# A change to a kernel

A Trainium2 kernel in raw Bass. Each change is traced through the code before it is run; then its result is given, and at the end why.

## The inputs

From the reference program:

~~~python
kernel_name = 'mk_xattn_ffn_d2_seqx_r8_58e187'
~~~

The reference program's inputs, by name, type and shape:

~~~text
x: float32 [32, 64, 256]
ctx_1024: float32 [32, 64, 128]
L0_xattn_Wq: float32 [256, 256]
L0_xattn_bq: float32 [256]
L0_xattn_Wk: float32 [128, 256]
L0_xattn_bk: float32 [256]
L0_xattn_Wv: float32 [128, 256]
L0_xattn_bv: float32 [256]
L0_xattn_Wkv_dca: float32 [128, 512]
L0_xattn_bkv_dca: float32 [512]
L0_xattn_qn_w: float32 [16]
L0_xattn_qn_b: float32 [16]
L0_xattn_kn_w: float32 [16]
L0_xattn_kn_b: float32 [16]
L0_xattn_kn_dca_w: float32 [16]
L0_xattn_kn_dca_b: float32 [16]
L0_xattn_Wo: float32 [256, 256]
L0_xattn_bo: float32 [256]
L0_ffn_gate_w: float32 [256, 768]
L0_ffn_up_w: float32 [256, 768]
L0_ffn_down_w: float32 [768, 256]
L0_ffn_gate_scale: float32 [768]
L0_ffn_up_scale: float32 [768]
L0_ffn_down_scale: float32 [256]
L1_xattn_Wq: float32 [256, 2048]
L1_xattn_Wk: float32 [128, 2048]
L1_xattn_Wv: float32 [128, 2048]
L1_xattn_Wo: float32 [2048, 256]
L1_xattn_gq: float32 [128]
L1_xattn_gk: float32 [128]
L1_ffn_w_gating: float32 [2, 256, 1024]
L1_ffn_w_linear: float32 [1024, 256]
~~~

## The kernel

This version passes the check below. Parts that the changes do not touch are left out, as marked.

~~~python
from contextlib import ExitStack
import numpy as np
import concourse.bass as bass
from concourse import mybir
F32 = mybir.dt.float32
F32R = mybir.dt.float32r
BF16 = mybir.dt.bfloat16
U32 = mybir.dt.uint32
U16 = mybir.dt.uint16
ALU = mybir.AluOpType
ACT = mybir.ActivationFunctionType
AX = mybir.AxisListType
P = 128
B, S, D, CD = 32, 64, 256, 128
ROWS = B * S
NT = ROWS // P
KD = D // P
PER = P // S
H = 16
LN_EPS = 1e-5
HD0 = D // H
DCA = 16
MAIN = S - DCA
QK_EPS = 1e-6
SCALE0 = HD0 ** -0.5
PAD = 32
GRP = P // PAD
NCH = H // GRP
I0 = 768
J0 = I0 // P
GT = 4
GR = GT * P
NG = NT // GT
EARLY = {3: (0,), 4: (1,), 5: (2, 3)}
DH = 128
RMS_EPS = 1e-5
SCALE1 = DH ** -0.5
HS = 2
HC = 2 * HS
NP = NT // 2
NS = H // HS
I1 = 1024
J1 = I1 // P
W0_COLS = KD * 2 * I0 + J0 * D
W1_COLS = KD * H * DH + H * DH
W2_COLS = KD * 2 * I1 + J1 * D
W_CHUNK = 256
W0_CHUNKS = W0_COLS // W_CHUNK
W_PIECE = 1024
W_PIECES = W1_COLS // W_PIECE
NU = NP * NS
E4M3_LEAST = 2.0 ** -6
RSQRT_MAGIC = float(0x5F3759DF)
def after(eng, sem, count):
    if isinstance(count, int) and count <= 0:
        return
    eng.wait_ge(sem, count)
def run_steps(eng, first, loop_first, loop_last, last, unroll, step):
    for i in range(first, loop_first):
        step(i, i % unroll)
    with eng.Fori(loop_first, loop_last - unroll + 1, unroll) as reg:
        for k in range(unroll):
            step(reg + k, (loop_first + k) % unroll)
    for i in range(loop_last, last):
        step(i, i % unroll)
def run_units(eng, step, pair):
    def one_pair(p, pp):
        for s in range(NS):
            if s == 1:
                pair(p, pp)
            step(p, NS * p + s, s, pp)
    one_pair(0, 0)
    with eng.Fori(1, NP - 2, 2) as p:
        for n in range(2):
            one_pair(p + n, 1 - n)
    one_pair(NP - 1, 1)
    for s in range(4):
        step(NP, NU + s, s, 0)
def run_groups(eng, steps, first, step):
    for g in range(first, 1):
        for j in range(steps):
            step(g, j, j % 2)
    with eng.Fori(1, NG - 1, 1) as g:
        for j in range(steps):
            step(g, j, j % 2)
    for j in range(steps):
        step(NG - 1, j, j % 2)
def live(i, n):
    return not isinstance(i, int) or 0 <= i < n
def build(nc, A, out):
    x_dram = A["x"].rearrange("b s d -> (b s) d").rearrange("(t p) d -> p t d", p=P)
    out_dram = out.rearrange("b s d -> (b s) d").rearrange("(t p) d -> p t d", p=P)
    ctx_rows = A["ctx_1024"].rearrange("b s d -> (b s) d")
    ctx_dram = ctx_rows.rearrange("(t p) d -> t p d", p=P)
    root = ExitStack()
    with root:
        def sb(stack, name, shape, dt=F32):
            return stack.enter_context(nc.sbuf_tensor(name, shape, dt))
        def sem(name):
            return root.enter_context(nc.semaphore(name))
        bank = [root.enter_context(nc.psum_tensor(f"bank{k}", [P, 512], F32)) for k in range(8)]
        x_sb = sb(root, "x_sb", [P, NT, D])
        ident = sb(root, "ident", [P, P])
        ones_col = sb(root, "ones_col", [P, 1])
        three_half = sb(root, "three_half", [P, 1])
        row_stats = sb(root, "row_stats", [P, NT, 2])
        row_bn = sb(root, "row_bn", [P, NT, 6])
        row_rstd = sb(root, "row_rstd", [P, NT, 1])
        row_u = sb(root, "row_u", [P, NT])
        row_v = sb(root, "row_v", [P, NT])
        rnd = sb(root, "rnd", [P, 2, W_CHUNK])
        gate_sc = sb(root, "gate_sc", [P, J0])
        up_sc = sb(root, "up_sc", [P, J0])
        down_sc = sb(root, "down_sc", [P, D])
        gq_gk = sb(root, "gq_gk", [P, 2])
        w2 = sb(root, "w2", [P, W2_COLS], BF16)
        w2_gu = w2[:, 0:KD * 2 * I1].rearrange("p (k s n) -> p k s n", k=KD, s=2)
        w2_down = w2[:, KD * 2 * I1:W2_COLS].rearrange("p (j n) -> p j n", j=J1)
        sr = ExitStack()
        w0_raw = sb(sr, "w0_raw", [P, W0_COLS])
        wraw = sb(sr, "wraw", [P, 2 * D + 2 * D + KD * D])
        sr.close()
        w1_hi = sb(root, "w1_hi", [P, W1_COLS], F32R)
        w1_lo = sb(root, "w1_lo", [P, W1_COLS], F32R)
        w1_q = [w[:, 0:KD * H * DH].rearrange("p (k n) -> p k n", k=KD) for w in (w1_hi, w1_lo)]
        w1_k = [w[:, KD * H * DH:W1_COLS] for w in (w1_hi, w1_lo)]
        s0 = ExitStack()
        w0 = sb(s0, "w0", [P, W0_COLS], F32R)
        w0_gu = w0[:, 0:KD * 2 * I0].rearrange("p (k s n) -> p k s n", k=KD, s=2)
        w0_down = w0[:, KD * 2 * I0:W0_COLS].rearrange("p (j n) -> p j n", j=J0)
        s0.close()
        m_lo = sb(root, "m_lo", [P, H, D], F32R)
# ... lines 133 to 290 left out
        GUESS_N, NEWT_N, AFF_N = 4, 12, 4
        LN_N = 1 + GUESS_N
        BIAS_DMAS = 4 + PER * (4 + 2 + 4)
        RS_N = 6 + GUESS_N + NEWT_N
        def clip_u(n):
            return min(n, NU) if isinstance(n, int) else n
        def clip(n):
            return min(n, NT) if isinstance(n, int) else n
        def newton_steps(eng, done, base, y, half, tmp, first=0, last=NEWT_N):
            for n in range(first, last, 4):
                if n:
                    eng.wait_ge(done, base + n)
                eng.tensor_tensor(tmp, y, y, ALU.mult).then_inc(done, 1)
                eng.wait_ge(done, base + n + 1)
                eng.tensor_tensor(tmp, tmp, half, ALU.mult).then_inc(done, 1)
                eng.wait_ge(done, base + n + 2)
                eng.tensor_tensor(tmp, three_half[:, :].to_broadcast(tmp.shape), tmp, ALU.subtract).then_inc(done, 1)
                eng.wait_ge(done, base + n + 3)
                eng.tensor_tensor(y, y, tmp, ALU.mult).then_inc(done, 1)
        def first_guess(eng, done, base, half, var_sum, scale, eps, y):
            eng.tensor_scalar(half, var_sum, scale * 0.5, eps * 0.5, ALU.mult, ALU.add).then_inc(done, 1)
            eng.tensor_scalar(y, var_sum, scale, eps, ALU.mult, ALU.add).then_inc(done, 1)
            eng.wait_ge(done, base + 2)
            eng.tensor_scalar(y.bitcast(U32), y.bitcast(U32), 1, None, ALU.logical_shift_right).then_inc(done, 1)
            eng.wait_ge(done, base + 3)
            eng.tensor_scalar(y.bitcast(U32), y.bitcast(U32), -1.0, RSQRT_MAGIC, ALU.mult, ALU.add).then_inc(done, 1)
        def weights_in(eng, g, j):
            u, chunks = J0 * g + j, W_PIECE // W_CHUNK
            if isinstance(g, int):
                if u % chunks == 0:
                    eng.wait_ge(piece_in[u // chunks], 2 * 16)
            elif j == 0:
                for s in piece_in[J0 // chunks + 1:]:
                    eng.wait_ge(s, 2 * 16)
        def e4m3_magic(eng, done, base, w, magic, power=None):
            if power is None:
                power, bits, exponent = magic, U32, 0x7F800000
            else:
                bits, exponent = U16, 0x7F80
            eng.tensor_scalar(power.bitcast(bits), w.bitcast(bits), exponent, None, ALU.bitwise_and).then_inc(done, 1)
            eng.wait_ge(done, base + 1)
            eng.tensor_scalar(magic, power, E4M3_LEAST, 1.5 * 2.0 ** 20, ALU.max, ALU.mult).then_inc(done, 1)
        def row_guess(dve, call, phase, t0, n):
            tiles = bass.ds(t0, n)
            even, odd = row_bn[:, tiles, 1:3], row_bn[:, tiles, 4:6]
            base = RS_N * call
            dve.wait_ge(row_steps, NT * phase + t0 + n)
            after(dve, rs, base)
            u, v, mean, var = row_u[:, 0:n], row_v[:, 0:n], row_stats[:, tiles, 0], row_stats[:, tiles, 1]
            dve.tensor_tensor(u, even[:, :, 0], odd[:, :, 0], ALU.add).then_inc(rs, 1)
            dve.tensor_tensor(v, even[:, :, 0], odd[:, :, 0], ALU.subtract).then_inc(rs, 1)
            dve.tensor_tensor(var, even[:, :, 1], odd[:, :, 1], ALU.add).then_inc(rs, 1)
            dve.wait_ge(rs, base + 3)
            dve.tensor_scalar(mean, u, 0.5, None, ALU.mult).then_inc(rs, 1)
            dve.tensor_tensor(v, v, v, ALU.mult).then_inc(rs, 1)
            dve.wait_ge(rs, base + 5)
            dve.scalar_tensor_tensor(var, v, D / 4, var, ALU.mult, ALU.add).then_inc(rs, 1)
            dve.wait_ge(rs, base + 6)
            first_guess(dve, rs, base + 6, u, var, 1.0 / D, LN_EPS, row_rstd[:, tiles, 0])
        def row_newton(dve, call, t0, n, first=0, last=NEWT_N):
            base = RS_N * call + 6 + GUESS_N
            dve.wait_ge(rs, base + first)
            newton_steps(dve, rs, base, row_rstd[:, bass.ds(t0, n), 0], row_u[:, 0:n], row_v[:, 0:n], first, last)
            dve.wait_ge(rs, base + last)
        def row_rstd_of(dve, call, phase, t0, n):
            row_guess(dve, call, phase, t0, n)
            row_newton(dve, call, t0, n)
        @block.sync
        def _(sp):
# ... lines 360 to 370 left out
            def bias(dst, src):
                nonlocal n
                sp.dma_start(dst, src).then_inc(bias_in, 16)
                n += 1
# ... lines 375 to 392 left out
            for s, name in enumerate(("L0_ffn_gate_w", "L0_ffn_up_w")):
                sp.dma_start(w0_raw[:, 0:KD * 2 * I0].rearrange("p (k s n) -> p k s n", k=KD, s=2)[:, :, s, :],
                             A[name].rearrange("(k p) n -> p k n", p=P)).then_inc(w0_in, 16)
            sp.dma_start(w0_raw[:, KD * 2 * I0:W0_COLS].rearrange("p (j n) -> p j n", j=J0),
                         A["L0_ffn_down_w"].rearrange("(j p) n -> p j n", p=P)).then_inc(w0_in, 16)
            sp.dma_start(gate_sc[:, :], A["L0_ffn_gate_scale"].rearrange("(j p) -> p j", p=P),
# ... lines 399 to 402 left out
            def step(i, k):
                t = i + 1
                if live(t, NT) and live(t - 2, NT):
                    sp.wait_ge(xT_done, t - 1)
                    sp.dma_start(a_ctx[:, (k + 1) % 2, :], ctx_dram[t]).then_inc(ctx_in[(k + 1) % 2], 16)
# ... lines 408 to 410 left out
            gu = [A["L1_ffn_w_gating"][s][k * P:(k + 1) * P, :] for k in range(KD) for s in range(2)]
            down = A["L1_ffn_w_linear"].rearrange("(j p) n -> p j n", p=P)
            for piece in range(W_PIECES):
                cols = slice(piece * W_PIECE, (piece + 1) * W_PIECE)
# ... lines 415 to 418 left out
                else:
                    js = slice((piece - 2 * KD) * J1 // 2, (piece - 2 * KD + 1) * J1 // 2)
                    sp.dma_start(w2_raw[:, cols].rearrange("p (j n) -> p j n", n=D), down[:, js, :]).then_inc(piece_in[piece], 16)
            sp.wait_ge(w1_lo_ready, H * DH // W_CHUNK)
            sp.dma_start(wv_raw, A["L1_xattn_Wv"].rearrange("p (h n) -> p h n", h=H)).then_inc(wvo_in, 16)
# ... lines 424 to 430 left out
            def load(p, pp):
                rows = ctx_rows[p * 2 * P:(p + 1) * 2 * P, :].rearrange("(a r) d -> r a d", a=2)
                sp.dma_start(c_ctx[:, pp, :, :], rows).then_inc(c_ctx_in[pp], 16)
# ... lines 434 to 445 left out
        def _(pool):
# ... lines 447 to 498 left out
            def step(g, j, par):
                u = J0 * g + j
                cols = bass.ds(u * W_CHUNK, W_CHUNK)
                pool.wait_ge(w2_magic, 2 * (u + 1))
                pool.tensor_tensor(w2_raw[:, cols], w2_raw[:, cols], rnd[:, par, :], ALU.add).then_inc(w2_added, 1)
                pool.wait_ge(w2_added, u + 1)
                pool.tensor_tensor(w2[:, cols], w2_raw[:, cols], rnd[:, par, :], ALU.subtract).then_inc(w2_ready, 1)
                pool.wait_ge(hid_hi_ready, u + 1)
                pool.tensor_tensor(hid_lo[:, par, :], hid[:, par, :], hid_hi[:, par, :].bitcast(F32), ALU.subtract).then_inc(hid_lo_ready, 1)
            run_groups(pool, J0, 0, step)
            pool.wait_ge(m_lo_ready, H // 2)
            pool.memset(p_blk[:], 0.0).then_inc(blk_zero, 1)
            def step(p, i, s, pp):
                par = s % 2
                u = i - 2
                if live(u, NU):
                    pool.wait_ge(p_shifted, u + 1)
                    pool.wait_ge(newton1, NEWT_N * i)
                    pool.tensor_tensor(pr[:, par, :, :], pr[:, par, :, :],
                                       rstd1[:, 1 - par, HC:2 * HC].unsqueeze(2).to_broadcast([P, HC, S]), ALU.mult).then_inc(p_scaled, 1)
                if live(i, NU + 1):
                    pool.wait_ge(guess1, GUESS_N * (i + 1))
                    newton_steps(pool, newton1, NEWT_N * i, rstd1[:, par, :], half1[:, :], tmp1[:, :])
            def pair(p, pp):
                pool.wait_ge(ctx_hi_ready, p + 1)
                pool.tensor_tensor(c_ctx_lo[:, pp, :, :], c_ctx[:, pp, :, :], c_ctx_hi[:, pp, :, :].bitcast(F32), ALU.subtract).then_inc(ctx_split, 1)
            run_units(pool, step, pair)
            def rounded(t, k):
                pool.wait_ge(d_magic, 2 * (t + 1))
                pool.tensor_tensor(d_xhat[:, k, :], d_xhat[:, k, :], d_rnd[:, k, :], ALU.add).then_inc(d_rounded, 1)
                pool.wait_ge(d_rounded, t + 1)
                pool.tensor_tensor(d_xhat[:, k, :], d_xhat[:, k, :], d_rnd[:, k, :], ALU.subtract).then_inc(d_xhat_ready, 1)
            for t in range(GT):
                rounded(t, t % 2)
            def hidden8(u, par):
                pool.wait_ge(hid_added, u + 1)
                after(pool, d_down_done, u - 1)
                pool.tensor_tensor(hid8[:, par, :], hid_r[:, par, :], h_rnd[:, par, :], ALU.subtract).then_inc(hid8_ready, 1)
            def step(g, j, par):
                u = J1 * g + j
                if j < GT and live(g + 1, NG):
                    rounded(GT * (g + 1) + j, j % 2)
                if live(u - 1, NG * J1):
                    hidden8(u - 1, 1 - par)
# ... lines 543 to 545 left out
        def _(dve):
# ... lines 547 to 550 left out
            def centre(base, views, sums):
                n = len(views)
                for view, total in zip(views, sums):
                    dve.tensor_reduce(total, view, AX.X, ALU.add).then_inc(centred, 1)
                dve.wait_ge(centred, base + n)
                dve.tensor_scalar(qk_mean[:, :], qk_mean[:, :], 1.0 / HD0, None, ALU.mult).then_inc(centred, 1)
                if n > 1:
                    dve.tensor_scalar(qk_half[:, :], qk_half[:, :], 1.0 / HD0, None, ALU.mult).then_inc(centred, 1)
                dve.wait_ge(centred, base + n + (2 if n > 1 else 1))
                for view, total in zip(views, sums):
                    dve.tensor_tensor(view, view, total.unsqueeze(2).to_broadcast(view.shape), ALU.subtract).then_inc(centred, 1)
# ... lines 562 to 576 left out
            def normalised(t, k):
                after(dve, xT_done, t - 1)
                dve.tensor_scalar(a_xhat[:, k, :], x_sb[:, t, :], row_stats[:, t, 0:1], row_rstd[:, t, :],
                                  ALU.subtract, ALU.mult).then_inc(xhat_ready, 1)
            normalised(0, 0)
            def step(i, k):
# ... lines 583 to 601 left out
                if live(t, NT):
# ... lines 603 to 606 left out
                    for seg, (lo, hi) in enumerate(((0, MAIN), (MAIN, S))):
                        for cp in range(2):
                            keys = bank[0][:, D:D + P].rearrange("p (b s) -> p b s", b=PER)[:, :, lo:hi]
                            dve.tensor_tensor(a_cT_lo[:, nxt, seg, :, cp, lo:hi], keys,
                                              a_cT_hi[:, nxt, seg, :, cp, lo:hi].bitcast(F32), ALU.subtract).then_inc(xT_lo_ready, 1)
                if isinstance(i, int) and i == A_FIRST:
                    dve.wait_ge(x_in, 16)
                    for r in range(GT, NT):
# ... lines 615 to 621 left out
                c = i
                if live(c, W0_CHUNKS):
                    if isinstance(i, int) and c == 0:
                        dve.wait_ge(w0_in, 3 * 16)
                    after(dve, w0_steps, 2 * (c - 1))
                    e4m3_magic(dve, magic_steps, 2 * c, w0_raw[:, bass.ds(c * W_CHUNK, W_CHUNK)], rnd[:, par, :])
                if live(t, NT):
                    dve.wait_ge(sum_ready, 2 * t + 2)
                    after(dve, prob_ready, 2 * (t - 1))
                    dve.reciprocal(sinv[:, nxt, :, :], ssum[:, :, :]).then_inc(inv_ready, 1)
                t = i + 1
                if live(t, NT):
                    if isinstance(i, int) and t == 0:
                        dve.wait_ge(bias_in, BIAS_DMAS * 16)
                        centre(3 * 2 + 2, [bqk[:, :, :].rearrange("p s (h d) -> p (s h) d", d=HD0)], [qk_mean[:, :]])
                        dve.wait_ge(centred, 3 * 2 + 2 + 3)
                    dve.wait_ge(qk_done, t + 1)
                    after(dve, scaled, t)
                    after(dve, sq_ready, t)
                    dve.tensor_tensor(qk_cent[:, :, :].rearrange("p h d -> p (h d)"), bank[1][:, :],
                                      bqk[:, :, :].rearrange("p s n -> p (s n)"), ALU.add).then_inc(cent_ready, 1)
                t = i
                if live(t, NT):
                    dve.wait_ge(v_done, t + 1)
                    after(dve, o_done, t - 1)
                    for b in range(PER):
                        for odd in range(2):
                            half = slice(odd * S, (odd + 1) * S)
                            place = v_blk[half, par, b, :, odd * HD0:(odd + 1) * HD0]
                            src = bank[2][half, b * D:(b + 1) * D].rearrange("p (r two d) -> p two r d", two=2, d=HD0)[:, odd]
                            bsrc = bv[half, :].rearrange("p (r two d) -> p two r d", two=2, d=HD0)[:, odd]
                            dve.tensor_tensor(place, src, bsrc, ALU.add).then_inc(v_ready, 1)
                if live(i + 2, NT):
                    normalised(i + 2, par)
                t = i + 1
                if live(t, NT):
                    base = LN_N * t
                    dve.wait_ge(sq_ready, t + 1)
                    dve.tensor_reduce(qk_mean[:, :], qk_sq[:, :, :], AX.X, ALU.add).then_inc(ln_steps, 1)
                    dve.wait_ge(ln_steps, base + 1)
                    first_guess(dve, ln_steps, base + 1, qk_half[:, :], qk_mean[:, :], 1.0 / HD0, QK_EPS, qk_rstd[:, :])
                t = i - 2
                if live(t, NT):
                    dve.wait_ge(y_done, t + 1)
                    dve.wait_ge(x_biased, t + 1)
                    dve.tensor_tensor(x_sb[:, t, :], bank[7][:, 0:D], x_sb[:, t, :], ALU.add).then_inc(x_updated, 1)
                    dve.wait_ge(x_updated, t + 1)
                    dve.bn_stats(row_bn[:, t, :], x_sb[:, t, :]).then_inc(row_steps, 1)
                t = i
                if live(t, NT):
                    dve.wait_ge(s_group, GRP * (t + 1))
                    after(dve, shifted, 4 * t)
                    for c in range(2):
                        half = bank[5 + c][:, :].rearrange("p (h s) -> p h s", s=S)
                        hh = slice(c * H // 2, (c + 1) * H // 2)
                        dve.tensor_reduce(smax[:, 0, hh], half[:, :, 0:MAIN], AX.X, ALU.max).then_inc(max_ready, 1)
                        dve.tensor_reduce(smax[:, 1, hh], half[:, :, MAIN:S], AX.X, ALU.max).then_inc(max_ready, 1)
                if isinstance(i, int) and i == NT:
                    row_rstd_of(dve, 2, 1, 0, NT - GT)
            run_steps(dve, A_FIRST, A_LOOP0, A_LOOP1, A_LAST, 2, step)
            dve.wait_ge(sc_in, 3 * 16)
            def transposed(t, k):
                after(dve, fT_done, t - 1)
                dve.tensor_scalar(f_xhat[:, k, :], x_sb[:, t, :], row_stats[:, t, 0:1], row_rstd[:, t, :],
                                  ALU.subtract, ALU.mult).then_inc(f_xhat_ready, 1)
            def transposed_lo(t, k):
                dve.wait_ge(fT_hi, t + 1)
                cols = bass.ds(t * P, P)
                dve.tensor_tensor(xT_lo[:, :, cols], bank[6 + k][:, 0:D].rearrange("p (k n) -> p k n", k=KD),
                                  xT_hi[:, :, cols].bitcast(F32), ALU.subtract).then_inc(fT_lo, 1)
            def xhat(t, k, to):
                dve.tensor_scalar(to[:, k, :], x_sb[:, t, :], row_stats[:, t, 0:1], row_rstd[:, t, :],
                                  ALU.subtract, ALU.mult).then_inc(c_xhat_ready, 1)
            def xhat_lo(t, k):
                dve.wait_ge(cxT_hi, t + 1)
                cols = bass.ds(t * P, P)
                dve.tensor_tensor(xT_lo[:, :, cols], bank[6 + k][:, 0:D].rearrange("p (k n) -> p k n", k=KD),
                                  xT_hi[:, :, cols].bitcast(F32), ALU.subtract).then_inc(cxT_lo, 1)
            for t in range(GT):
                transposed(t, t % 2)
                transposed_lo(t, t % 2)
            row_rstd_of(dve, 3, 1, NT - GT, GT)
            def step(g, j, par):
                u = J0 * g + j
                t = GT * (g + 1) + j
                more = j < GT and live(t, NT)
                if more:
                    transposed(t, j % 2)
                dve.wait_ge(up_done, u + 1)
                dve.wait_ge(silu_ready, u + 1)
                after(dve, hid_lo_ready, u - 1)
                dve.scalar_tensor_tensor(hid[:, par, :], bank[2 + par][:, :], up_sc[:, j:j + 1], silu[:, par, :],
                                         ALU.mult, ALU.mult).then_inc(hid_ready, 1)
                if more:
                    transposed_lo(t, j % 2)
                early = EARLY.get(j, ()) if live(g - 1, NG) else ()
                if j == 3 and early:
                    row_newton(dve, g + 3, GT * (g - 1), GT, 4)
                for r in early:
                    xhat(GT * (g - 1) + r, r % 2, f_next)
                cols = bass.ds(u * W_CHUNK, W_CHUNK)
                weights_in(dve, g, j)
                dve.wait_ge(w1_hi_ready, u + 1)
                dve.tensor_tensor(w1_lo[:, cols], w1_raw[:, cols], w1_hi[:, cols].bitcast(F32), ALU.subtract).then_inc(w1_lo_ready, 1)
                after(dve, w2_ready, u - 1)
                e4m3_magic(dve, w2_magic, 2 * u, w2_raw[:, cols], rnd[:, par, :])
                for r in early:
                    xhat_lo(GT * (g - 1) + r, r % 2)
                if j == 1 and live(g - 1, NG):
                    group_output(g - 1)
                if j == 2 and live(g - 1, NG):
                    row_guess(dve, g + 3, 2, GT * (g - 1), GT)
                    row_newton(dve, g + 3, GT * (g - 1), GT, 0, 4)
            def group_output(g):
                for b in range(2):
                    if b == 0:
                        dve.wait_ge(down_done, J0 * (g + 1))
                    after(dve, f_updated, GT * g + 2 * b)
                    two = bank[4 + b][:, :].rearrange("p (r n) -> p r n", r=2)
                    rows = x_sb[:, bass.ds(GT * g + 2 * b, 2), :]
                    dve.tensor_tensor(y_tmp[:, :, :], two, down_sc[:, :].unsqueeze(1).to_broadcast([P, 2, D]), ALU.mult).then_inc(f_scaled, 1)
                    dve.wait_ge(f_scaled, 2 * g + b + 1)
                    dve.tensor_tensor(rows, y_tmp[:, :, :], rows, ALU.add).then_inc(f_updated, 2)
                    dve.wait_ge(f_updated, GT * g + 2 * b + 2)
                    for r in range(2):
                        dve.bn_stats(row_bn[:, GT * g + 2 * b + r, :], x_sb[:, GT * g + 2 * b + r, :]).then_inc(row_steps, 1)
            run_groups(dve, J0, 0, step)
            group_output(NG - 1)
            row_rstd_of(dve, 7, 2, NT - GT, GT)
            for n in range(H // 2):
                dve.wait_ge(m_hi_ready, n + 1)
                dve.tensor_tensor(m_lo[:, 2 * n:2 * n + 2, :].rearrange("p h n -> p (h n)"), bank[1 + n % 2][:, :],
                                  m_hi[:, 2 * n:2 * n + 2, :].bitcast(F32).rearrange("p h n -> p (h n)"), ALU.subtract).then_inc(m_lo_ready, 1)
            dve.wait_ge(m_lo_ready, H // 2)
            dve.memset(sums[:, :, :], 1.0).then_inc(sums_set, 1)
            dve.wait_ge(sums_set, 1)
            dve.wait_ge(g_in, 2 * 16)
            dve.tensor_tensor(gk_q[:, :], gq_gk[:, 0:1], gq_gk[:, 1:2], ALU.mult).then_inc(g_ready, 1)
            for t in range(NT - GT, NT + 1):
                if t < NT:
                    xhat(t, t % 2, c_xhat)
                if t > NT - GT:
                    xhat_lo(t - 1, (t - 1) % 2)
            def ctx_lo(p, pp):
                dve.wait_ge(cT_hi, p + 1)
                dve.tensor_tensor(c_cT_lo[:, pp, :, :], bank[2][:, 0:2 * P].rearrange("p (a n) -> p a n", a=2),
                                  c_cT_hi[:, pp, :, :].bitcast(F32), ALU.subtract).then_inc(cT_lo, 1)
            ctx_lo(0, 0)
            dve.wait_ge(blk_zero, 1)
            def step(p, i, s, pp):
                par = s % 2
                u = i - 1
                if live(u, NU):
                    dve.wait_ge(newton1, NEWT_N * (u + 1))
                    after(dve, kT_done, u - 1)
                    dve.tensor_tensor(k_sc[:, 1 - par, :, :], k_bank[1 - par][:, :].rearrange("p (h n) -> p h n", n=DH),
                                      rstd1[:, 1 - par, 0:HC].unsqueeze(2).to_broadcast([P, HC, DH]), ALU.mult).then_inc(k_scaled, 1)
                if live(i, NU):
                    dve.wait_ge(k_sq_ready, i + 1)
                    dve.tensor_reduce(sums[:, par, 0:HC], k_sq[:, :, :], AX.X, ALU.add).then_inc(k_sum_ready, 1)
                if live(i, NU + 1):
                    dve.wait_ge(k_sum_ready, clip_u(i + 1))
                    after(dve, q_sum_ready, i)
                    after(dve, p_scaled, i - 2)
                    first_guess(dve, guess1, GUESS_N * i, half1[:, :], sums[:, par, :], 1.0 / DH, RMS_EPS, rstd1[:, par, :])
                if s == 4 and live(i - 5, NU):
                    output(p - 1)
                u = i - 2
                if live(u, NU):
                    dve.wait_ge(p_exp, u + 1)
                    dve.tensor_reduce(psums[:, :], pr[:, par, :, :], AX.X, ALU.add).then_inc(psum_ready, 1)
                u = i - 4
                if live(u, NU):
                    dve.wait_ge(z_hi_ready, u + 1)
                    dve.tensor_tensor(z_lo[:, :, :].rearrange("p h n -> p (h n)"), bank[5][:, :],
                                      z_hi[:, :, :].bitcast(F32).rearrange("p h n -> p (h n)"), ALU.subtract).then_inc(z_lo_ready, 1)
                u = i - 2
                if live(u, NU):
                    dve.wait_ge(psum_ready, u + 1)
                    dve.reciprocal(pinv[:, par, :], psums[:, :]).then_inc(pinv_ready, 1)
                    dve.wait_ge(pinv_ready, u + 1)
                    after(dve, pT_done, u - 1)
                    for b in range(PER):
                        q = slice(b * S, (b + 1) * S)
                        dve.tensor_tensor(p_blk[q, par, :, q], pr[q, par, :, :],
                                          pinv[q, par, :].unsqueeze(2).to_broadcast([S, HC, S]), ALU.mult).then_inc(p_ready, 1)
                u = i - 3
                if live(u, NU):
                    dve.wait_ge(pT_hi_ready, u + 1)
                    dve.tensor_tensor(pT_lo[:, :, :], bank[4][:, :].rearrange("p (c n) -> p c n", n=P),
                                      pT_hi[:, :, :].bitcast(F32), ALU.subtract).then_inc(pT_lo_ready, 1)
                if live(i, NU):
                    dve.wait_ge(sq_done, i + 1)
                    dve.tensor_copy(sums[:, 1 - par, HC:2 * HC], bank[3][:, HC * S:HC * S + HC]).then_inc(q_sum_ready, 1)
                u = i - 1
                s4 = bank[3][:, 0:HC * S].rearrange("p (h s) -> p h s", s=S)
                if live(u, NU):
                    dve.wait_ge(s_done, u + 1)
                    dve.tensor_reduce(pmax[:, :], s4, AX.X, ALU.max).then_inc(pmax_ready, 1)
                    dve.wait_ge(pmax_ready, u + 1)
                    after(dve, p_ready, 2 * (u - 1))
                    dve.tensor_tensor(pr[:, 1 - par, :, :], s4, pmax[:, :].unsqueeze(2).to_broadcast([P, HC, S]), ALU.subtract).then_inc(p_shifted, 1)
                if s == 5 and live(i + 3, NU):
                    ctx_lo(p + 1, 1 - pp)
            def output(p):
                dve.wait_ge(out_done, NS * (p + 1))
                tiles = bass.ds(2 * p, 2)
                dve.tensor_tensor(x_sb[:, tiles, :], bank[6][:, :].rearrange("p (a n) -> p a n", a=2), x_sb[:, tiles, :], ALU.add).then_inc(c_updated, 1)
                dve.wait_ge(c_updated, p + 1)
                for a in range(2):
                    dve.bn_stats(row_bn[:, 2 * p + a, :], x_sb[:, 2 * p + a, :]).then_inc(row_steps, 1)
            run_units(dve, step, lambda p, pp: None)
            row_rstd_of(dve, 8, 3, 0, NT - GT)
            output(NP - 1)
            def transposed8(t, k):
                after(dve, dT_done, t - 1)
                dve.tensor_scalar(d_xhat[:, k, :], x_sb[:, t, :], row_stats[:, t, 0:1], row_rstd[:, t, :],
                                  ALU.subtract, ALU.mult).then_inc(d_normed, 1)
                dve.wait_ge(d_normed, t + 1)
                e4m3_magic(dve, d_magic, 2 * t, d_xhat[:, k, :], d_rnd[:, k, :])
            for t in range(GT):
                transposed8(t, t % 2)
            row_rstd_of(dve, 9, 3, NT - GT, GT)
            def step(g, j, par):
                u = J1 * g + j
                if j < GT and live(g + 1, NG):
                    transposed8(GT * (g + 1) + j, j % 2)
                if live(u - 1, NG * J1):
                    hidden8(u - 1, 1 - par)
                if j == 2 and live(g - 1, NG):
                    group_output8(g - 1)
            def hidden8(u, par):
                dve.wait_ge(gelu_ready, u + 1)
                dve.tensor_tensor(hid_b[:, par, :], gelu_b[:, par, :], up_b[:, par, :], ALU.mult).then_inc(hid_b_ready, 1)
                dve.wait_ge(hid_b_ready, u + 1)
                after(dve, hid8_ready, u - 1)
                e4m3_magic(dve, h_magic, 2 * u, hid_b[:, par, :], h_rnd[:, par, :], h_pow[:, :])
                dve.wait_ge(h_magic, 2 * u + 2)
                dve.tensor_tensor(hid_r[:, par, :], hid_b[:, par, :], h_rnd[:, par, :], ALU.add).then_inc(hid_added, 1)
            def group_output8(g):
                for b in range(2):
                    if b == 0:
                        dve.wait_ge(d_down_done, J1 * (g + 1))
                    after(dve, d_updated, GT * g + 2 * b)
                    two = bank[4 + b][:, :].rearrange("p (r n) -> p r n", r=2)
                    rows = x_sb[:, bass.ds(GT * g + 2 * b, 2), :]
                    dve.tensor_copy(y_b[:, :, :], two).then_inc(d_rounded_y, 1)
                    dve.wait_ge(d_rounded_y, 2 * g + b + 1)
                    dve.tensor_tensor(rows, y_b[:, :, :], rows, ALU.add).then_inc(d_updated, 2)
# ... lines 871 to 874 left out
        def _(act):
# ... lines 876 to 923 left out
            def transposed_hi(t, k):
                act.wait_ge(fT_done, t + 1)
                act.activation(xT_hi[:, :, bass.ds(t * P, P)], bank[6 + k][:, 0:D].rearrange("p (k n) -> p k n", k=KD), ACT.Copy).then_inc(fT_hi, 1)
            def xhat_hi(t, k):
                act.wait_ge(cxT_done, t + 1)
                act.activation(xT_hi[:, :, bass.ds(t * P, P)], bank[6 + k][:, 0:D].rearrange("p (k n) -> p k n", k=KD), ACT.Copy).then_inc(cxT_hi, 1)
            for t in range(GT):
                transposed_hi(t, t % 2)
            def hidden_hi(u, par):
                act.wait_ge(hid_ready, u + 1)
                after(act, down_done, u - 1)
                act.activation(hid_hi[:, par, :], hid[:, par, :], ACT.Copy).then_inc(hid_hi_ready, 1)
            def step(g, j, par):
                u = J0 * g + j
                act.wait_ge(gate_done, u + 1)
                after(act, hid_ready, u - 1)
                act.activation(silu[:, par, :], bank[par][:, :], ACT.Silu, scale=gate_sc[:, j:j + 1]).then_inc(silu_ready, 1)
                if live(u - 1, NG * J0):
                    hidden_hi(u - 1, 1 - par)
                t = GT * (g + 1) + j
                if j < GT and live(t, NT):
                    transposed_hi(t, j % 2)
                for r in EARLY.get(j, ()) if live(g - 1, NG) else ():
                    xhat_hi(GT * (g - 1) + r, r % 2)
                weights_in(act, g, j)
                cols = bass.ds(u * W_CHUNK, W_CHUNK)
                act.activation(w1_hi[:, cols], w1_raw[:, cols], ACT.Copy).then_inc(w1_hi_ready, 1)
            run_groups(act, J0, 0, step)
            hidden_hi(NG * J0 - 1, 1)
            for n in range(H // 2):
                if n % 2 == 0:
# ... lines 955 to 961 left out
            def ctx_hi(p, pp):
                act.wait_ge(cT_done, p + 1)
                act.activation(c_cT_hi[:, pp, :, :].rearrange("p a n -> p (a n)"), bank[2][:, 0:2 * P], ACT.Copy).then_inc(cT_hi, 1)
            ctx_hi(0, 0)
            act.wait_ge(g_ready, 1)
            def step(p, i, s, pp):
# ... lines 968 to 986 left out
                if live(i, NU):
# ... lines 988 to 991 left out
                    act.activation(qT[:, par, :, :].rearrange("p h n -> p (h n)"), bank[0][:, :], ACT.Copy).then_inc(qT_ready, 1)
                if s == 5 and live(i + 3, NU):
                    ctx_hi(p + 1, 1 - pp)
                u = i - 3
# ... lines 996 to 999 left out
            def pair(p, pp):
                act.wait_ge(c_ctx_in[pp], 8 * (p - pp) + 16)
                act.activation(c_ctx_hi[:, pp, :, :], c_ctx[:, pp, :, :], ACT.Copy).then_inc(ctx_hi_ready, 1)
            run_units(act, step, pair)
            def transposed_evac(t, k):
                act.wait_ge(dT_done, t + 1)
                act.activation(xT8[:, :, bass.ds(t * P, P)], bank[6 + k][:, 0:D].rearrange("p (k n) -> p k n", k=KD), ACT.Copy).then_inc(dT_ready, 1)
            for t in range(GT):
                transposed_evac(t, t % 2)
            def step(g, j, par):
                u = J1 * g + j
                act.wait_ge(d_gate_done, u + 1)
                after(act, gelu_ready, u - 1)
                act.activation(gate_b[:, par, :], bank[par][:, :], ACT.Copy).then_inc(gate_b_ready, 1)
                act.wait_ge(d_up_done, u + 1)
                after(act, hid_b_ready, u - 1)
                act.activation(up_b[:, par, :], bank[2 + par][:, :], ACT.Copy).then_inc(up_b_ready, 1)
                if live(u - 1, NG * J1):
                    gelu(u - 1, 1 - par)
                if 1 <= j <= GT and live(g + 1, NG):
                    transposed_evac(GT * (g + 1) + j - 1, (j - 1) % 2)
            def gelu(u, par):
                act.wait_ge(gate_b_ready, u + 1)
                after(act, hid_b_ready, u - 1)
                act.activation(gelu_b[:, par, :], gate_b[:, par, :], ACT.Gelu_apprx_tanh).then_inc(gelu_ready, 1)
            run_groups(act, J1, 0, step)
            gelu(NG * J1 - 1, 1)
        def three(out_, w, v, start, stop, last_of=None):
            (wh, wl), (vh, vl) = w, v
            nc.tensor.matmul(out_, wh, vh, start=start, stop=False)
            nc.tensor.matmul(out_, wh, vl, start=False, stop=False)
            return nc.tensor.matmul(out_, wl, vh, start=False, stop=stop)
        def each_once(cT):
            return cT.rearrange("p b c s -> p (b c s)")[:, S:3 * S]
        @block.tensor
        def _(pe):
# ... lines 1036 to 1070 left out
                t = i + 1
                if live(t, NT):
                    pe.wait_ge(xT_lo_ready, 5 * (t + 1))
                    after(pe, cent_ready, t)
                    for kk in range(KD):
                        last = three(bank[1][:, 0:D], (a_xT_hi[:, nxt, kk, :], a_xT_lo[:, nxt, kk, :]),
                                     (wq_hi[:, kk, :], wq_lo[:, kk, :]), kk == 0, kk == KD - 1)
                    for seg in range(2):
                        last = three(bank[1][:, D:2 * D], (each_once(a_cT_hi[:, nxt, seg]), each_once(a_cT_lo[:, nxt, seg])),
                                     (wkv_hi[:, 0, seg, :], wkv_lo[:, 0, seg, :]), seg == 0, seg == 1)
                    last.then_inc(qk_done, 1)
                t = i - 2
                if live(t, NT):
                    pe.wait_ge(o_rows_ready, t + 1)
                    for kk in range(KD):
                        last = nc.tensor.transpose(bank[7][:, D + kk * P:D + (kk + 1) * P], o_rows[:, kk * P:(kk + 1) * P], ident[:, :])
                    last.then_inc(oT_done, 1)
                t = i
                if live(t, NT):
                    pe.wait_ge(affine, AFF_N * (t + 1))
                    after(pe, pt_evac, 2 * (t - 1))
                    for s in range(2):
                        for c in range(NCH):
                            last = nc.tensor.transpose(bank[3 + s][:, c * P:(c + 1) * P],
                                                       qk_pad[:, par, s, c, :, :].rearrange("p g d -> p (g d)"), ident[:, :])
                    last.then_inc(t_done, 1)
                t = i - 2
                if live(t, NT):
                    pe.wait_ge(o_evac, t + 1)
                    for kk in range(KD):
                        last = nc.tensor.matmul(bank[7][:, 0:D], oT[:, kk, :], wo0[:, kk, :], start=kk == 0, stop=kk == KD - 1)
                    last.then_inc(y_done, 1)
                t = i
                if live(t, NT):
                    pe.wait_ge(t_evac, 2 * (t + 1))
                    after(pe, shifted, 4 * t)
                    for g in (0, 2, 1, 3):
                        rows = slice(g * PAD, (g + 1) * PAD)
                        if g % 2:
                            pe.wait_ge(s_group, GRP * t + 1 + g // 2)
                        for c in range(NCH):
                            h = GRP * g + c
                            for b in range(PER):
                                q = slice(b * S, (b + 1) * S)
                                last = nc.tensor.matmul(bank[5 + g // 2][q, (h % 8) * S:(h % 8 + 1) * S],
                                                        qkT[rows, 0, c, q], qkT[rows, 1, c, q], start=True, stop=True)
                        last.then_inc(s_group, 1)
                t = i - 1
                if live(t, NT):
                    pe.wait_ge(prob_ready, 2 * (t + 1))
                    pe.wait_ge(t_evac, 2 * clip(t + 2))
                    for hp in range(H // 2):
                        last = nc.tensor.transpose(bank[3 + hp // 4][:, (hp % 4) * P:(hp % 4 + 1) * P],
                                                   prob[:, nxt, 2 * hp:2 * hp + 2, :].rearrange("p h s -> p (h s)"), ident[:, :])
                    last.then_inc(pt_done, 1)
            run_steps(pe, A_FIRST, A_LOOP0, A_LOOP1, A_LAST, 2, step)
            pe.wait_ge(w0_steps, 2 * W0_CHUNKS)
            def transposed(t, k):
                pe.wait_ge(f_xhat_ready, t + 1)
                after(pe, fT_lo, t - 1)
                for kk in range(KD):
                    last = nc.tensor.transpose(bank[6 + k][:, kk * P:(kk + 1) * P], f_xhat[:, k, kk * P:(kk + 1) * P], ident[:, :])
                last.then_inc(fT_done, 1)
            def xhat_T(t, k, par, source):
                pe.wait_ge(c_xhat_ready, t + 1)
                for kk in range(KD):
                    last = nc.tensor.transpose(bank[6 + k][:, kk * P:(kk + 1) * P], source[:, par, kk * P:(kk + 1) * P], ident[:, :])
                last.then_inc(cxT_done, 1)
            for t in range(GT):
                transposed(t, t % 2)
            def down(g, j, par):
                u = J0 * g + j
                pe.wait_ge(hid_lo_ready, u + 1)
                if j == 0:
                    after(pe, f_updated, GT * g)
                for r in range(GT):
                    for n, part in enumerate((hid_hi, hid_lo)):
                        last = nc.tensor.matmul(bank[4 + r // 2][:, (r % 2) * D:(r % 2 + 1) * D],
                                                part[:, par, r * P:(r + 1) * P], w0_down[:, j, :],
                                                start=j == 0 and n == 0 and r % 2 == 0,
                                                stop=j == J0 - 1 and n == 1, skip_group_check=True)
                last.then_inc(down_done, 1)
            def step(g, j, par):
                u = J0 * g + j
                rows = bass.ds(g * GR, GR)
                if j == 0:
                    pe.wait_ge(fT_lo, GT * (g + 1))
                for s, (done, free) in enumerate(((gate_done, silu_ready), (up_done, hid_ready))):
                    after(pe, free, u - 1)
                    for kk in range(KD):
                        w = w0_gu[:, kk, s, j * P:(j + 1) * P]
                        nc.tensor.matmul(bank[2 * s + par][:, :], w, xT_hi[:, kk, rows], start=kk == 0, stop=False)
                        last = nc.tensor.matmul(bank[2 * s + par][:, :], w, xT_lo[:, kk, rows], start=False, stop=kk == KD - 1)
                    last.then_inc(done, 1)
                t = GT * (g + 1) + j
                if j < GT and live(t, NT):
                    transposed(t, j % 2)
                for r in EARLY.get(j, ()) if live(g - 1, NG) else ():
                    xhat_T(GT * (g - 1) + r, r % 2, r % 2, f_next)
                if j >= 2:
                    down(g, j - 2, par)
                elif live(g - 1, NG):
                    down(g - 1, J0 + j - 2, par)
            run_groups(pe, J0, 0, step)
            down(NG - 1, J0 - 2, 0)
            down(NG - 1, J0 - 1, 1)
            pe.wait_ge(w2_ready, NG * J0)
            pe.wait_ge(wvo_in, 3 * 16)
            for n in range(H // 2):
                if n % 2 == 0:
                    after(pe, wvT_ready, n // 2)
                    for hh in range(4):
                        last = nc.tensor.transpose(bank[0][:, hh * P:(hh + 1) * P], wv_raw[:, 2 * n + hh, :], ident[:, :])
                    last.then_inc(wvT_done, 1)
                    pe.wait_ge(wvT_ready, n // 2 + 1)
                after(pe, m_lo_ready, n - 1)
                for e in range(2):
                    h = 2 * n + e
                    last = nc.tensor.matmul(bank[1 + n % 2][:, e * D:(e + 1) * D], wvT[:, h % 4, :], wo_raw[:, h, :], start=True, stop=True)
                last.then_inc(m_done, 1)
            pe.wait_ge(m_lo_ready, H // 2)
            for t in range(NT - GT, NT):
                after(pe, cxT_lo, t - 1)
                xhat_T(t, t % 2, t % 2, c_xhat)
            pe.wait_ge(cxT_lo, NT)
            def ctx_T(p, pp):
                pe.wait_ge(c_ctx_in[pp], 8 * (p - pp) + 16)
                for a in range(2):
                    last = nc.tensor.transpose(bank[2][:, a * P:(a + 1) * P], c_ctx[:, pp, a, :], ident[:, :])
                last.then_inc(cT_done, 1)
            ctx_T(0, 0)
            def step(p, i, s, pp):
                par = s % 2
                if live(i, NU):
                    if s == 0:
                        pe.wait_ge(cT_lo, p + 1)
                    after(pe, k_scaled, i - 1)
                    cols = slice(s * HS * DH, (s + 1) * HS * DH)
                    for a in range(2):
                        last = three(k_bank[par][:, a * HS * DH:(a + 1) * HS * DH], (c_cT_hi[:, pp, a, :], c_cT_lo[:, pp, a, :]),
                                     (w1_k[0][:, cols], w1_k[1][:, cols]), True, True)
                    last.then_inc(k_done, 1)
                u = i - 4
                if live(u, NU):
                    zp = 1 - pp if s < 4 else pp
                    pe.wait_ge(pT_lo_ready, u + 1)
                    if s == 4:
                        pe.wait_ge(ctx_split, p + 1)
                    after(pe, z_lo_ready, u)
                    for a in range(2):
                        couples = slice(a * HS, (a + 1) * HS)
                        last = three(bank[5][:, a * HS * P:(a + 1) * HS * P].rearrange("p (c n) -> p c n", n=P),
                                     (c_ctx_hi[:, zp, a, :], c_ctx_lo[:, zp, a, :]), (pT_hi[:, couples, :], pT_lo[:, couples, :]), True, True)
                    last.then_inc(z_done, 1)
                u = i - 1
                if live(u, NU):
                    pe.wait_ge(k_scaled, u + 1)
                    after(pe, kT_ready, u)
                    if s == 6:
                        pe.wait_ge(cT_lo, min(p + 2, NP) if isinstance(p, int) else p + 2)
                    for n in range(HC):
                        last = nc.tensor.transpose(bank[2][:, n * P:(n + 1) * P], k_sc[:, 1 - par, n, :], ident[:, :])
                    last.then_inc(kT_done, 1)
                if live(i, NU):
                    after(pe, qT_ready, i)
                    rows = bass.ds(p * 2 * P, 2 * P)
                    for hh in range(HS):
                        h = HS * s + hh
                        for kk in range(KD):
                            last = three(bank[0][:, hh * 2 * P:(hh + 1) * 2 * P], tuple(w[:, kk, h * DH:(h + 1) * DH] for w in w1_q),
                                         (xT_hi[:, kk, rows], xT_lo[:, kk, rows]), kk == 0, kk == KD - 1)
                    last.then_inc(q_done, 1)
                if s == 5 and live(i + 3, NU):
                    pe.wait_ge(kT_ready, i)
                    ctx_T(p + 1, 1 - pp)
                u = i - 1
                if live(u, NU):
                    pe.wait_ge(kT_ready, u + 1)
                    pe.wait_ge(qT_ready, u + 1)
                    after(pe, p_shifted, u)
                    pe.wait_ge(q_sum_ready, i)
                    for n in range(HC):
                        for b in range(PER):
                            q = slice(b * S, (b + 1) * S)
                            last = nc.tensor.matmul(bank[3][q, n * S:(n + 1) * S], qT[:, 1 - par, n % HS * 2 + n // HS, q],
                                                    kT[:, 1 - par, n, q], start=True, stop=True)
                    last.then_inc(s_done, 1)
                u = i - 3
                if live(u, NU):
                    pe.wait_ge(p_ready, 2 * (u + 1))
                    after(pe, pT_lo_ready, u)
                    for n in range(HC):
                        last = nc.tensor.transpose(bank[4][:, n * P:(n + 1) * P], p_blk[:, 1 - par, n, :], ident[:, :])
                    last.then_inc(pT_done, 1)
                if live(i, NU):
                    pe.wait_ge(q_sq_ready, i + 1)
                    after(pe, p_shifted, i - 1)
                    for n in range(HC):
# ... lines 1269 to 1271 left out
                if live(u, NU):
# ... lines 1273 to 1276 left out
                    for n in range(HC):
                        h = HS * z_step + n % HS
                        for m, (z, w) in enumerate(((z_hi, m_hi), (z_hi, m_lo), (z_lo, m_hi))):
                            last = nc.tensor.matmul(bank[6][:, n // HS * D:(n // HS + 1) * D], z[:, n, :], w[:, h, :],
                                                    start=z_step == 0 and n == 0 and m == 0,
                                                    stop=z_step == NS - 1 and n % HS == HS - 1 and m == 2, skip_group_check=True)
                    last.then_inc(out_done, 1)
            run_units(pe, step, lambda p, pp: None)
            pe.wait_ge(w2_ready, NG * J0)
            def transposed8(t, k):
                pe.wait_ge(d_xhat_ready, t + 1)
                after(pe, dT_ready, t - 1)
                for kk in range(KD):
                    last = nc.tensor.transpose(bank[6 + k][:, kk * P:(kk + 1) * P], d_xhat[:, k, kk * P:(kk + 1) * P], ident[:, :])
                last.then_inc(dT_done, 1)
            for t in range(GT):
                transposed8(t, t % 2)
            def down8(g, j, par):
                u = J1 * g + j
                pe.wait_ge(hid8_ready, u + 1)
                if j == 0:
                    after(pe, d_updated, GT * g)
                for r in range(GT):
                    last = nc.tensor.matmul(bank[4 + r // 2][:, (r % 2) * D:(r % 2 + 1) * D],
                                            hid8[:, par, r * P:(r + 1) * P], w2_down[:, j, :],
                                            start=j == 0 and r % 2 == 0, stop=j == J1 - 1, skip_group_check=True)
                last.then_inc(d_down_done, 1)
            def step(g, j, par):
# ... lines 1305 to 1308 left out
                for s, (done, free) in enumerate(((d_gate_done, gate_b_ready), (d_up_done, up_b_ready))):
# ... lines 1310 to 1313 left out
                    last.then_inc(done, 1)
                if 1 <= j <= GT and live(g + 1, NG):
                    transposed8(GT * (g + 1) + j - 1, (j - 1) % 2)
                if j >= 3:
                    down8(g, j - 3, 1 - par)
                elif live(g - 1, NG):
                    down8(g - 1, J1 + j - 3, 1 - par)
            run_groups(pe, J1, 0, step)
            for j in range(J1 - 3, J1):
                down8(NG - 1, j, j % 2)
INPUTS = ["x", "ctx_1024"] + ["L0_xattn_" + n for n in (
# ... lines 1325 to 1328 left out
def kernel(**inputs):
# ... lines 1330 to 1333 left out
    for name in INPUTS:
        a = np.ascontiguousarray(inputs[name])
        arrays["in_" + name] = a
        dram[name] = nc.dram_tensor("in_" + name, a.shape, mybir.dt.from_np(a.dtype), kind="ExternalInput").ap()
    out = nc.dram_tensor("out_x", (B, S, D), F32, kind="ExternalOutput").ap()
# ... lines 1339 to 1342 left out
~~~

## The check

Each version is built for the chip and then run in the instruction-level simulator with its race detector on. The run must end, and the outputs must be finite and agree with the reference within bounds. A version can fail by a data race, a semaphore race, a deadlock, NaN or inf, wrong values, a read of memory that it has not written, or a refusal by the build. The simulator fills memory that was never written with NaN and refuses most reads of bytes that still belong to an earlier tile. The race detector takes semaphore waits and drains, with what follows from them, as order. Queue order serves between TensorE's matmuls and transposes, except in the row-tile case below; on another engine it does not order a compute instruction's write after an earlier compute instruction's read, whatever the distance. It also counts as data races, when nothing orders them, two engines on one PSUM bank and 32-partition quadrant, reads included; two matmuls from different row tiles of one tiling mode into one bank and quadrant; and two Pool instructions in which different Q7 cores both read or both write the same 16 partitions, the cores being counted from each operand's start partition. A wait on an engine's compute instruction covers its earlier compute instructions. Most reads of SBUF or PSUM bytes last written under another tensor's name are refused, padding included.

## Change 1, to the kernel above

~~~diff
--- before.py
+++ after.py
@@ -31,7 +31,7 @@
 GT = 4
 GR = GT * P
 NG = NT // GT
-EARLY = {3: (0,), 4: (1,), 5: (2, 3)}
+EARLY = {4: (0, 1), 5: (2, 3)}
 DH = 128
 RMS_EPS = 1e-5
 SCALE1 = DH ** -0.5
@@ -715,7 +715,7 @@
                 if more:
                     transposed_lo(t, j % 2)
                 early = EARLY.get(j, ()) if live(g - 1, NG) else ()
-                if j == 3 and early:
+                if j == 4 and early:
                     row_newton(dve, g + 3, GT * (g - 1), GT, 4)
                 for r in early:
                     xhat(GT * (g - 1) + r, r % 2, f_next)
@@ -729,7 +729,7 @@
                     xhat_lo(GT * (g - 1) + r, r % 2)
                 if j == 1 and live(g - 1, NG):
                     group_output(g - 1)
-                if j == 2 and live(g - 1, NG):
+                if j == 3 and live(g - 1, NG):
                     row_guess(dve, g + 3, 2, GT * (g - 1), GT)
                     row_newton(dve, g + 3, GT * (g - 1), GT, 0, 4)
             def group_output(g):
@@ -1163,14 +1163,14 @@
                         last = nc.tensor.matmul(bank[2 * s + par][:, :], w, xT_lo[:, kk, rows], start=False, stop=kk == KD - 1)
                     last.then_inc(done, 1)
                 t = GT * (g + 1) + j
+                if j >= 2:
+                    down(g, j - 2, par)
+                elif live(g - 1, NG):
+                    down(g - 1, J0 + j - 2, par)
                 if j < GT and live(t, NT):
                     transposed(t, j % 2)
                 for r in EARLY.get(j, ()) if live(g - 1, NG) else ():
                     xhat_T(GT * (g - 1) + r, r % 2, r % 2, f_next)
-                if j >= 2:
-                    down(g, j - 2, par)
-                elif live(g - 1, NG):
-                    down(g - 1, J0 + j - 2, par)
             run_groups(pe, J0, 0, step)
             down(NG - 1, J0 - 2, 0)
             down(NG - 1, J0 - 1, 1)
~~~

### Trace

1. The hunks in order.
 - `EARLY` becomes `{4: (0, 1), 5: (2, 3)}`. Tile r=0 of group g-1 moves from j=3 to j=4 on DVE, ACT and PE, touching `f_next`, banks 6/7, `c_xhat_ready`, `cxT_done`, `cxT_hi` and `cxT_lo`.
 - The second half of `row_newton` moves from j==3 to j==4 (`row_rstd`, `row_u`, `row_v`, `rs`).
 - `row_guess` and Newton steps 0-4 move from j==2 to j==3.
 - On PE, `down` is issued before `transposed` and `xhat_T` (banks 4/5, `down_done`).

2. Trips: J0=6, NG=4, NT=16, GT=4. At g=0 `live(-1, 4)` is false, so nothing is early. g=1,2 run in the Fori and g=3 is unrolled. `early` is non-empty at j=4, so every call g+3 (4, 5, 6) gets both its halves.

3. Does `rs` still count correctly? RS_N = 6+4+12 = 22. For g=1, call 4 has base 88. `row_guess` brings it to 98, the first Newton half to 102 at j=3, and the second half starts with `wait_ge(rs, 98 + 4)` and ends by waiting for 110. Call 5 begins at 110. Between the halves DVE runs step 4's `transposed` branch (not taken, j=4), `hid` and the weight pieces; none writes `row_u` or `row_v`. Consistent.

4. Are the statistics ready? `group_output(g-1)` at j=1 makes `row_steps` 32+4g; the guess at j=3 waits for NT*2 + 4(g-1) + 4, the same number. `xhat(0)` and `xhat(1)` follow `dve.wait_ge(rs, base + last)`, and `x_sb` was waited through `f_updated`.

5. Bank 6/7 reuse, g=1, j=4: `xhat_T(0)` writes bank 6, last used by tile 4g+6 (`transposed`, j=2); `xhat_T(1)` writes bank 7, last used at j=3. Could a reader still be there? PE waits `c_xhat_ready` t+1, which DVE raises after `transposed_lo` of j=3, and that waited `fT_hi`. A wait on an engine's compute instruction covers its earlier compute instructions, so both the ACT and DVE reads are done. At j=5 tile r=2 reuses bank 6: its `xhat` follows `xhat_lo(0)` and `xhat_lo(1)`, which waited `cxT_hi`. The next group's `transposed` at j=0 waits `f_xhat_ready`, raised behind `xhat_lo` of r=2,3. The final PE loop at t=12 waits `cxT_lo` 11, covering tile 10 in bank 6.

6. `f_next` slots: r=0→0, r=1→1, both written at j=4 before either is reused. r=2 writes slot 0 at j=5, after DVE waited `cxT_hi` for r=0 and r=1, hence after `cxT_done`. The next group's r=0 follows `xhat_lo` of r=2 likewise. Its allocation is among the omitted lines; the visible uses are closed.

7. Can step j=4 lock? DVE issues both `xhat`s before `dve.wait_ge(w1_hi_ready, u + 1)`. ACT reaches `w1_hi` after `xhat_hi(0)` and `(1)`, needing `cxT_done`, which PE gives after `xhat_T(0)` and `(1)`. PE first runs `down(g, 2)`, waiting `hid_lo_ready` u-1. Pool's unit u-2 needs `w2_magic` from DVE step u-2 and `hid_hi_ready` from ACT step u-1, itself needing only `gate_done` u and `down_done` u-3. All precede PE step u's down. No cycle.

8. Does the earlier `down` lock at group borders? At (g,1) `down(g-1, 5)` waits `hid_lo_ready` 6g: Pool unit 6g-1, magic from DVE (g-1,5), ACT's `hidden_hi` at (g,0). At (g,2) `down(g, 0)` also waits `f_updated` 4g, from `group_output(g-1)` at the end of DVE (g,1). That needs `down_done` 6g and the j=1 transposes, both issued in PE step (g,1). At g=0, j=2, `f_updated` 0 is skipped and unit 0 is ready. All satisfiable.

9. Does any consumer use `down_done` to cover a transpose now issued behind it? ACT's `after(act, down_done, u - 1)` guards `hid_hi`; Pool's `hid_lo` write follows `hid_hi_ready`; DVE's wait guards banks 4/5. Reads of `f_xhat` are guarded by `fT_done`. None leans on the old order. Accumulation in banks 4/5 keeps its order j=0..5 and `start` only at j=0; transposes go to other banks.

10. `xT_hi` and `xT_lo` overwrites: group g-1's gate/up matmuls precede `xhat_T` in PE order, and matmuls complete in program order as the Trainium skill's TensorE page states. `cxT_done` therefore covers them.

11. Weighing: counts, banks, slots and the wait graph close. The riskiest access is `xhat_T(1)` into bank 7 directly after the j=3 transpose, closed by `pe.wait_ge(c_xhat_ready, t + 1)`. Omitted lines hold setup and parts of other phases as far as seen. A pass is forecast.

Verdict before the run: it passes the check (chance of passing: 93 in 100).

### Result

The version passed the check.

## Why change 1 passed

A near version deadlocked:

~~~text
DeadlockException: Deadlock detected!
simulate(): machine quiescent with 21 timeline(s) still parked — deadlock:
  Core 0: PE waits for DVE, DVE waits for ACT, ACT waits for PE.
  The program has branches, so an instruction said to be still to come may never run.
  Core 0: PE is stuck at I-8782 (Matmult, kernel.py:1148): f_updated (Sem164) is 2 and must be >= 4. DVE I-3383 (TensorTensor, kernel.py:744) adds 2 on each pass of its loop, and DVE is stuck in that loop at I-12009; 5 more instructions would add to it.
  Core 0: DVE i
~~~

From that version to this one:

~~~diff
--- before.py
+++ after.py
@@ -715,6 +715,4 @@
                 if more:
                     transposed_lo(t, j % 2)
-                if j in (1, 2) and live(g - 1, NG):
-                    group_output(g - 1, (j - 1,))
                 early = EARLY.get(j, ()) if live(g - 1, NG) else ()
                 if j == 4 and early:
@@ -730,9 +728,11 @@
                 for r in early:
                     xhat_lo(GT * (g - 1) + r, r % 2)
+                if j == 1 and live(g - 1, NG):
+                    group_output(g - 1)
                 if j == 3 and live(g - 1, NG):
                     row_guess(dve, g + 3, 2, GT * (g - 1), GT)
                     row_newton(dve, g + 3, GT * (g - 1), GT, 0, 4)
-            def group_output(g, halves):
-                for b in halves:
+            def group_output(g):
+                for b in range(2):
                     if b == 0:
                         dve.wait_ge(down_done, J0 * (g + 1))
@@ -747,5 +747,5 @@
                         dve.bn_stats(row_bn[:, GT * g + 2 * b + r, :], x_sb[:, GT * g + 2 * b + r, :]).then_inc(row_steps, 1)
             run_groups(dve, J0, 0, step)
-            group_output(NG - 1, (0, 1))
+            group_output(NG - 1)
             row_rstd_of(dve, 7, 2, NT - GT, GT)
             for n in range(H // 2):
~~~

The fragile place is the PE hunk. `down` now precedes `transposed`, so in step (g,2) `down(g, 0)` waits with `after(pe, f_updated, GT * g)` before the j=2 transposes are issued. The DVE increments behind that count must therefore not need those transposes.

Here `if j == 1 and live(g - 1, NG):` calls `group_output(g - 1)`, whose two halves each add 2. At g=1, `f_updated` reaches 4 before DVE enters j=2. That call needs `down_done` 6, which PE issues in step (1,1).

In the near version the second half ran at j=2, after `transposed_lo(t, j % 2)`. The message shows PE at `f_updated` 2, needing 4. DVE waits for ACT, likely on `fT_hi`. ACT waits for PE, likely on `fT_done`, which only the j=2 transposes behind the stuck `down` raise. The message does not name these last two semaphores.

The deciding rule comes from the code: each engine takes its waits in program order, so an increment placed behind a wait that depends on it never comes. Bank and slot reuse is closed by `c_xhat_ready` and `cxT_hi`.

On a chip. No chip run of this version is shown, and a pass in the simulator leaves that open.

The trace in hindsight. Step 8 decided it: `f_updated` 4g comes "from `group_output(g-1)` at the end of DVE (g,1)", and needs only work of PE step (g,1). That is the edge the near version broke.

Step 7 is false in "itself needing only gate_done u and down_done u-3". `hidden_hi(u-2)` in ACT step u-1 also has `act.wait_ge(hid_ready, u - 1)`, and the `silu` before it waits `hid_ready` u-2. DVE raises both by its step u-2, before it needs anything from PE step u's `down`, so the conclusion stands.

Step 3 is false in placing "the weight pieces" between the Newton halves. The first half ends step j=3, behind that step's weight work, and the second half runs in j=4 ahead of `weights_in(dve, g, j)`, so only the `hid` instruction lies between them. Its conclusion stands.

The recounts hold: `rs` 88, 98, 102, 110; `row_steps` 32+4g; `cxT_lo` 11 covering tile 10. Step 11 ranked the bank 7 write as riskiest, though step 8 had closed the tighter spot. The pass settles the lock doubts of steps 7 and 8 in the simulator.

To carry over. When a wait-bearing block is moved ahead of other work in an engine's step, follow the awaited semaphore to the step and position that raises it, and check that nothing before that increment needs the work now issued behind the wait.
